# A change to a kernel

A Trainium2 kernel in Tile for eight cores. Each change is traced through the code before it is run; then its result is given, and at the end why.

## The reference

~~~python
import numpy as np
import jax
import jax.numpy as jnp
def _softmax(x, axis=-1):
    return jax.nn.softmax(x, axis=axis)
def _gelu(x):
    return jax.nn.gelu(x, approximate=True)
def _silu(x):
    return jax.nn.silu(x)
def _sigmoid(x):
    return jax.nn.sigmoid(x)
def _layernorm(x, axis=-1, eps=1e-5):
    m = jnp.mean(x, axis=axis, keepdims=True)
    v = jnp.var(x, axis=axis, keepdims=True)
    return (x - m) / jnp.sqrt(v + eps)
def _scatter_add(tgt, idx, src, axis=0):
    return tgt.at[idx].add(src)
def _segment_sum(src, seg, n):
    return jax.ops.segment_sum(src, seg, n)
kernel_name = 'mk_adj_resnorm_d2_adj_256_42c066'
def setup_float32(seed: int = 0):
    np.random.seed(seed)
    _w = jnp.asarray
    def _rec_inputs():
        import jax
        import jax.numpy as jnp
        _gk = jax.random.key(0)
        x = 7.22e-05 + 1 * jax.random.normal(jax.random.fold_in(_gk, 1), (16, 1024, 256), jnp.float32)
        _w = (1.0 + jnp.arange(1024, dtype=jnp.float32)) ** -0.5
        _w = _w / _w.mean()
        _pij = jnp.clip(0.00390625 * _w[:, None] * _w[None, :], 0.0, 1.0)
        _a = jax.random.uniform(jax.random.fold_in(_gk, 2), (16, 1024, 1024)) < _pij
        _af = _a.astype(jnp.float32)
        adj = _af
        return x, adj
    x, adj = _rec_inputs()
    def _L0_gnn_setup():
        import jax, jax.numpy as jnp
        import numpy as np
        EPS = 1e-05
        ALPHA = 0.2
        def _bn(x, gamma, beta):
            red = tuple(range(x.ndim - 1))
            mean = jnp.mean(x, axis=red, keepdims=True)
            var = jnp.mean(jnp.square(x - mean), axis=red, keepdims=True)
            return (x - mean) * jax.lax.rsqrt(var + EPS) * gamma + beta
        key = jax.random.key(0)
        ks = jax.random.split(key, 5)
        B, N, Fin, Fout = (32, 1024, 256, 256)
        h = jax.random.normal(ks[0], (B, N, Fin), dtype=jnp.float32)
        adj = (jax.random.uniform(ks[1], (B, N, N), dtype=jnp.float32) > 0.9).astype(jnp.float32)
        W = jax.random.normal(ks[2], (Fout, Fin), dtype=jnp.float32) * (1.0 / np.sqrt(Fin))
        a1 = jax.random.normal(ks[3], (Fout,), dtype=jnp.float32) * 0.1
        a2 = jax.random.normal(ks[4], (Fout,), dtype=jnp.float32) * 0.1
        return {'h': h, 'adj': adj, 'W': W, 'a1': a1, 'a2': a2, 'g1': jnp.ones((N,), jnp.float32), 'b1': jnp.zeros((N,), jnp.float32), 'g2': jnp.ones((N,), jnp.float32), 'b2': jnp.zeros((N,), jnp.float32), 'g3': jnp.ones((Fout,), jnp.float32), 'b3': jnp.zeros((Fout,), jnp.float32)}
    _L0_gnn_all = _L0_gnn_setup()
    _L0_gnn_in = {k: v for k, v in _L0_gnn_all.items() if k in ('W', 'a1', 'a2', 'g1', 'b1', 'g2', 'b2', 'g3', 'b3', )}
    del _L0_gnn_all
    def _L1_gnn_setup():
        import jax, jax.numpy as jnp
        import numpy as np
        B, N, F = (2, 2048, 256)
        OUT = 256
        H = 4
        NEG_SLOPE = 0.2
        key = jax.random.key(0)
        ks = jax.random.split(key, 10)
        inputs = jax.random.normal(ks[0], (B, N, F), dtype=jnp.float32)
        adj = jax.random.bernoulli(ks[1], 0.02, (B, N, N)).astype(jnp.float32)
        adj = jnp.maximum(adj, jnp.eye(N, dtype=jnp.float32)[None])
        adj_seq = jax.random.normal(ks[2], (B, N, N), dtype=jnp.float32)
        s = 1.0 / np.sqrt(F)
        W = jax.random.normal(ks[3], (H, F, OUT), dtype=jnp.float32) * s
        so = 1.0 / np.sqrt(OUT)
        w1 = jax.random.normal(ks[4], (H, OUT), dtype=jnp.float32) * so
        b1 = jnp.zeros((H,), dtype=jnp.float32)
        w2 = jax.random.normal(ks[5], (H, OUT), dtype=jnp.float32) * so
        b2 = jnp.zeros((H,), dtype=jnp.float32)
        alpha = jnp.full((H,), 0.5, dtype=jnp.float32)
        bias = jnp.zeros((H, OUT), dtype=jnp.float32)
        return {'inputs': inputs, 'adj': adj, 'adj_seq': adj_seq, 'W': W, 'w1': w1, 'b1': b1, 'w2': w2, 'b2': b2, 'alpha': alpha, 'bias': bias}
    _L1_gnn_all = _L1_gnn_setup()
    _L1_gnn_in = {k: v for k, v in _L1_gnn_all.items() if k in ('W', 'w1', 'b1', 'w2', 'b2', 'alpha', 'bias', )}
    del _L1_gnn_all
    return {
        "x": x,
        "adj": adj,
        "L0_gnn_W": _L0_gnn_in["W"],
        "L0_gnn_a1": _L0_gnn_in["a1"],
        "L0_gnn_a2": _L0_gnn_in["a2"],
        "L0_gnn_g1": _L0_gnn_in["g1"],
        "L0_gnn_b1": _L0_gnn_in["b1"],
        "L0_gnn_g2": _L0_gnn_in["g2"],
        "L0_gnn_b2": _L0_gnn_in["b2"],
        "L0_gnn_g3": _L0_gnn_in["g3"],
        "L0_gnn_b3": _L0_gnn_in["b3"],
        "L1_gnn_W": _L1_gnn_in["W"],
        "L1_gnn_w1": _L1_gnn_in["w1"],
        "L1_gnn_b1": _L1_gnn_in["b1"],
        "L1_gnn_w2": _L1_gnn_in["w2"],
        "L1_gnn_b2": _L1_gnn_in["b2"],
        "L1_gnn_alpha": _L1_gnn_in["alpha"],
        "L1_gnn_bias": _L1_gnn_in["bias"],
    }
def reference_float32(x, adj, L0_gnn_W, L0_gnn_a1, L0_gnn_a2, L0_gnn_g1, L0_gnn_b1, L0_gnn_g2, L0_gnn_b2, L0_gnn_g3, L0_gnn_b3, L1_gnn_W, L1_gnn_w1, L1_gnn_b1, L1_gnn_w2, L1_gnn_b2, L1_gnn_alpha, L1_gnn_bias):
    import jax
    import jax.numpy as jnp
    def _L0_gnn_ref(h, adj, W, a1, a2, g1, b1, g2, b2, g3, b3):
        import jax, jax.numpy as jnp
        import numpy as np
        EPS = 1e-05
        ALPHA = 0.2
        def _bn(x, gamma, beta):
            red = tuple(range(x.ndim - 1))
            mean = jnp.mean(x, axis=red, keepdims=True)
            var = jnp.mean(jnp.square(x - mean), axis=red, keepdims=True)
            return (x - mean) * jax.lax.rsqrt(var + EPS) * gamma + beta
        Wh = jnp.einsum('bnf,of->bno', h, W)
        ei = Wh @ a1
        ej = Wh @ a2
        att = ei[:, :, None] + ej[:, None, :]
        att = _bn(att, g1, b1)
        att = jnp.where(att >= 0, att, ALPHA * att)
        att = _bn(att, g2, b2)
        att = jax.nn.softmax(att, axis=2)
        att = att * adj
        h_prime = jnp.einsum('bij,bjo->bio', att, Wh)
        h_prime = _bn(h_prime, g3, b3)
        return jax.nn.elu(h_prime)
    def _L1_gnn_ref(inputs, adj, adj_seq, W, w1, b1, w2, b2, alpha, bias):
        import jax, jax.numpy as jnp
        import numpy as np
        B, N, F = (2, 2048, 256)
        OUT = 256
        H = 4
        NEG_SLOPE = 0.2
        bias_mat = -1000000000.0 * (1.0 - adj)
        coefs_adj = jax.nn.softmax(adj_seq, axis=-1)
        def head(Wh, w1h, b1h, w2h, b2h, ah, bh):
            fts = jnp.einsum('bnf,fo->bno', inputs, Wh)
            f1 = fts @ w1h + b1h
            f2 = fts @ w2h + b2h
            logits = f1[:, :, None] + f2[:, None, :]
            coefs_logits = jax.nn.softmax(jax.nn.leaky_relu(logits, NEG_SLOPE) + bias_mat, axis=-1)
            coefs = ah * coefs_logits + (1.0 - ah) * coefs_adj
            vals = jnp.einsum('bnm,bmo->bno', coefs, fts) + bh
            return jax.nn.elu(vals + inputs)
        outs = jax.vmap(head)(W, w1, b1, w2, b2, alpha, bias)
        return jnp.mean(outs, axis=0)
    x = _layernorm(x + _L0_gnn_ref(x, adj, L0_gnn_W, L0_gnn_a1, L0_gnn_a2, L0_gnn_g1, L0_gnn_b1, L0_gnn_g2, L0_gnn_b2, L0_gnn_g3, L0_gnn_b3), axis=-1)
    x = _layernorm(x + _L1_gnn_ref(x, adj, adj, L1_gnn_W, L1_gnn_w1, L1_gnn_b1, L1_gnn_w2, L1_gnn_b2, L1_gnn_alpha, L1_gnn_bias), axis=-1)
    return x
def setup_inputs():
    return {k: jnp.asarray(v).astype(jnp.bfloat16) for k, v in setup_float32(0).items()}
def reference(**inputs):
    out = reference_float32(**{k: v.astype(jnp.float32) for k, v in inputs.items()})
    return jax.tree.map(lambda v: v.astype(jnp.bfloat16), out)
~~~

## The kernel

This version passes the check below. Parts that the changes do not touch are left out, as marked.

~~~python
import concourse.bass as bass
import concourse.tile as tile
from concourse import mybir
from concourse.kernels.custom_comms.operand import get_peer_info
from concourse.libnrt import PhysicalAddress, logical_to_physical_core_id
from concourse.masks import make_identity
AF = mybir.ActivationFunctionType
OP = mybir.AluOpType
BF = mybir.dt.bfloat16
F32 = mybir.dt.float32
AX = mybir.AxisListType
N = 1024
NB = 2
NT = 8
F = 256
H = 4
EPS = 1e-5
BIG = 1e13
F1MAX = 36.0
def input_shard_spec():
    return {}
def exact_path(tc, ins, out, sv):
    nc = tc.nc
    V, G, S, T = nc.vector, nc.gpsimd, nc.scalar, nc.tensor
    MUL, ADD, SUB, MAX, MIN = OP.mult, OP.add, OP.subtract, OP.max, OP.min
    x, adj = ins["x"], ins["adj"]
    hd = nc.dram_tensor("hd", [16, N, F], F32)
    with tc.sbuf_pool(name="fc", bufs=1) as fc, tc.sbuf_pool(name="fw", bufs=2) as fw, tc.psum_pool(name="fp_", bufs=2) as fp:
        idb = fc.tile([128, 128], BF, name="idb")
        make_identity(nc, idb[:])
        idf = fc.tile([128, 128], F32, name="idf")
        V.tensor_copy(idf[:], idb[:])
        onf = fc.tile([128, 128], F32, name="onf")
        V.memset(onf[:], 1.0)
        mh = fc.tile([128, F], F32, name="mh")
        V.memset(mh[:], -0.5)
        def rowvec(nm, ap, n):
            t = fc.tile([128, n], BF, name=nm)
            nc.sync.dma_start(out=t[:], in_=ap.partition_broadcast(128))
            f = fc.tile([128, n], F32, name=nm + "f")
            V.tensor_copy(f[:], t[:])
            return f
# ... lines 43 to 52 left out
        om = fc.tile([128, H], F32, name="fom")
        V.tensor_scalar(om[:], al[:], -1.0, 1.0, MUL, ADD)
        W0 = fc.tile([128, 2, F], BF, name="fW0")
        nc.sync.dma_start(out=W0[:], in_=ins["L0_gnn_W"].rearrange("(ob p) f -> p ob f", p=128))
        W0T = fc.tile([128, 2, F], BF, name="fW0T")
        for kb in range(2):
            for ob in range(2):
                pt = fp.tile([128, 128], BF, name="ptb")
                T.transpose(pt[:], W0[:, ob, kb * 128 : (kb + 1) * 128], idb[:])
                V.tensor_copy(W0T[:, kb, ob * 128 : (ob + 1) * 128], pt[:])
        W1b = fc.tile([128, 2, H, F], BF, name="fW1b")
        W1 = fc.tile([128, 2, H, F], F32, name="fW1")
# ... lines 65 to 67 left out
        acc3 = fc.tile([128, 2, F], F32, name="acc3")
        V.memset(acc3[:], 0.0)
        def spread(dst, col):
            for q in range(2):
                pb = fp.tile([128, 512], F32, name="ps512")
                for k in range(4):
                    j = q * 4 + k
                    T.matmul(pb[:, k * 128 : (k + 1) * 128], col[:, j : j + 1].to_broadcast([128, 128]), idf[:], start=True, stop=True, skip_group_check=True)
                V.tensor_copy(dst[:, q * 512 : (q + 1) * 512], pb[:])
        sB = fc.tile([128, N], F32, name="sB")
        AB = fc.tile([128, N], F32, name="AB")
        DB = fc.tile([128, N], F32, name="DB")
# ... lines 80 to 82 left out
        def softmax_exp(dst, src):
            m = fw.tile([128, 2], F32, name="fm_")
            V.tensor_reduce(m[:, 0:1], src, AX.X, MAX)
            V.tensor_scalar(m[:, 0:1], m[:, 0:1], -1.0, None, MUL)
            S.activation(dst, src, AF.Exp, bias=m[:, 0:1])
            V.tensor_reduce(m[:, 1:2], dst, AX.X, ADD)
            V.reciprocal(m[:, 1:2], m[:, 1:2])
            return m[:, 1:2]
        def apply_rows(p, rhs):
            pT = fw.tile([128, NT, 128], F32, name="pT", bufs=1)
            for q in range(2):
                pb = fp.tile([128, 512], F32, name="ps512")
                for k in range(4):
                    j = q * 4 + k
                    T.transpose(pb[:, k * 128 : (k + 1) * 128], p[:, j * 128 : (j + 1) * 128], idf[:])
                V.tensor_copy(pT[:, q * 4 : q * 4 + 4, :].rearrange("p a b -> p (a b)"), pb[:])
            o = fp.tile([128, F], F32, name="po")
            for j in range(NT):
                T.matmul(o[:], pT[:, j, :], rhs[:, j, :], start=j == 0, stop=j == NT - 1)
            return o
        def elu(dst, u):
            e = fw.tile([128, F], F32, name="fe")
            V.tensor_scalar(e[:], u, 0.0, None, MIN)
            S.activation(e[:], e[:], AF.Exp)
            V.tensor_scalar(e[:], e[:], -1.0, None, ADD)
            V.tensor_tensor(dst, e[:], u, MAX)
        def layernorm(dst, v):
            st = fw.tile([128, 6], F32, name="fst")
            mv = fw.tile([128, 2], F32, name="fmv")
            V.bn_stats(st[:], v)
            V.bn_aggr(mv[:], st[:])
            V.tensor_scalar(mv[:, 1:2], mv[:, 1:2], EPS, None, ADD)
            G.tensor_tensor(mv[:, 1:2], mv[:, 1:2], mh[:, 0:1], OP.pow)
            V.tensor_scalar(dst, v, mv[:, 0:1], mv[:, 1:2], SUB, MUL)
        def rowdot(dst, a, w):
            t = fw.tile([128, F], F32, name="fdot")
            V.tensor_tensor(t[:], a, w, MUL)
            V.tensor_reduce(dst, t[:], AX.X, ADD)
        with tc.For_i(0, 16, 1) as b:
            xb = fw.tile([128, NT, F], BF, name="fxb", bufs=1)
            nc.sync.dma_start(out=xb[:], in_=x[bass.ds(b, 1)][0].rearrange("(t p) f -> p t f", p=128))
            ab = fw.tile([128, NT, N], BF, name="fab", bufs=1)
            nc.sync.dma_start(out=ab[:], in_=adj[bass.ds(b, 1)][0].rearrange("(t p) m -> p t m", p=128))
            xT = fw.tile([128, 2, N], BF, name="fxT", bufs=1)
            for t in range(NT):
                for kb in range(2):
                    pt = fp.tile([128, 128], BF, name="ptb")
                    T.transpose(pt[:], xb[:, t, kb * 128 : (kb + 1) * 128], idb[:])
                    V.tensor_copy(xT[:, kb, t * 128 : (t + 1) * 128], pt[:])
            Wh = fw.tile([128, NT, F], F32, name="fWh", bufs=1)
            ec = fw.tile([128, 2, NT], F32, name="fec")
            for t in range(NT):
                o = fp.tile([128, F], F32, name="po")
# ... lines 136 to 140 left out
            cc = fw.tile([128, NT], F32, name="fcc")
# ... lines 142 to 144 left out
            cB = fw.tile([128, N], F32, name="cB", bufs=1)
            spread(cB, cc)
            for t in range(NT):
                z = fw.tile([128, N], F32, name="fz")
                y = fw.tile([128, N], F32, name="fy")
# ... lines 150 to 156 left out
                hr = fw.tile([128, F], F32, name="fhr")
# ... lines 158 to 160 left out
                h2 = fw.tile([128, F], F32, name="fh2")
                V.tensor_tensor(h2[:], hr[:], hr[:], MUL)
                V.tensor_tensor(acc3[:, 1, :], acc3[:, 1, :], h2[:], ADD)
        tot = fp.tile([128, 512], F32, name="ps512")
        T.matmul(tot[:], onf[:], acc3[:].rearrange("p a b -> p (a b)"), start=True, stop=True)
        m3 = fc.tile([128, 2, F], F32, name="m3")
        s3 = fc.tile([128, 2, F], F32, name="s3_")
# ... lines 168 to 175 left out
        with tc.For_i(0, 16, 1) as b:
            xb = fw.tile([128, NT, F], BF, name="fxb", bufs=1)
            nc.sync.dma_start(out=xb[:], in_=x[bass.ds(b, 1)][0].rearrange("(t p) f -> p t f", p=128))
            ab = fw.tile([128, NT, N], BF, name="fab", bufs=1)
            nc.sync.dma_start(out=ab[:], in_=adj[bass.ds(b, 1)][0].rearrange("(t p) m -> p t m", p=128))
            hh = fc.tile([128, NT, F], F32, name="fhh")
            nc.sync.dma_start(out=hh[:], in_=hd[bass.ds(b, 1)][0].rearrange("(t p) f -> p t f", p=128))
            x1 = fc.tile([128, NT, F], F32, name="fx1")
            x1T = fc.tile([128, 2, N], F32, name="fx1T")
            acc = fc.tile([128, NT, F], F32, name="facc")
            V.memset(acc[:], 0.0)
            for t in range(NT):
                u = fw.tile([128, F], F32, name="fu")
                V.tensor_tensor(u[:], hh[:, t, :], s3[:, 0, :], MUL)
                V.tensor_tensor(u[:], u[:], s3[:, 1, :], ADD)
                v = fw.tile([128, F], F32, name="fv_")
# ... lines 192 to 194 left out
                pb = fp.tile([128, 512], F32, name="ps512")
# ... lines 196 to 198 left out
            for h in range(H):
                hs = slice(h * F, (h + 1) * F)
                ft = fc.tile([128, NT, F], F32, name="fft")
                fcx = fw.tile([128, 2, NT], F32, name="fcx")
                for t in range(NT):
                    o = fp.tile([128, F], F32, name="po")
# ... lines 205 to 211 left out
                f2B = fw.tile([128, N], F32, name="cB", bufs=1)
                spread(f2B, fcx[:, 1, :])
                for t in range(NT):
                    z = fw.tile([128, N], F32, name="fz")
                    y = fw.tile([128, N], F32, name="fy")
                    c = fw.tile([128, 1], F32, name="fcs")
# ... lines 218 to 224 left out
                    c2 = fw.tile([128, 1], F32, name="fcs2")
# ... lines 226 to 229 left out
                    u = fw.tile([128, F], F32, name="fu")
                    V.tensor_tensor(u[:], o[:], bi[:, hs], ADD)
                    V.tensor_tensor(u[:], u[:], x1[:, t, :], ADD)
                    v = fw.tile([128, F], F32, name="fv_")
                    elu(v[:], u[:])
                    V.tensor_tensor(acc[:, t, :], acc[:, t, :], v[:], ADD)
            ob = fw.tile([128, NT, F], BF, name="fob", bufs=1)
            for t in range(NT):
                v = fw.tile([128, F], F32, name="fv_")
# ... lines 239 to 241 left out
def kernel(tc, ins, outs):
    nc = tc.nc
    GRP = [list(range(8))]
    x, adj, out = ins["x"], ins["adj"], outs[0]
    import contextlib
    with contextlib.ExitStack() as outer, contextlib.ExitStack() as ctx:
# ... lines 248 to 256 left out
        ET = mybir.EngineType
        V, G, S, T = nc.vector, nc.gpsimd, nc.scalar, nc.tensor
        MUL, ADD, SUB, MAX, MIN = OP.mult, OP.add, OP.subtract, OP.max, OP.min
        pid = nc.sync.partition_id()
        first = [pid == 0, nc.scalar.partition_id() == 0]
        def mine(ap, b):
            return ap[bass.ds(pid * 2 + b, 1)]
        xT = l0p.tile([128, 2, NB, N], BF, name="xT", tag="xT")
        aT = l0p.tile([128, 4], BF, name="aT")
        W0 = l0p.tile([128, 2, F], BF, name="W0")
# ... lines 267 to 273 left out
        prm = l0p.tile([128, 128], BF, name="prm")
# ... lines 275 to 280 left out
        adjT = big.tile([128, NB, NT, N], BF, name="adjT")
        xn = l0b.tile([128, NB * NT, F], BF, name="xn")
        W1 = cst.tile([128, 2, H, F], BF, name="W1")
        w12 = l0p.tile([128, 2, H, F], BF, name="w12")
        hb = l0p.tile([128, 3, H], BF, name="hb")
        bias = cst.tile([128, H, F], BF, name="bias")
        def late_loads():
            q = nc.sync
            for h in range(H):
                q.dma_start(out=W1[:, :, h, :], in_=ins["L1_gnn_W"][h].rearrange("(kb p) o -> p kb o", p=128))
            for k, nm in enumerate(("L1_gnn_w1", "L1_gnn_w2")):
                q.dma_start(out=w12[:, k], in_=ins[nm].rearrange("h o -> (h o)").partition_broadcast(128).rearrange("p (h o) -> p h o", h=H))
            for k, nm in enumerate(("L1_gnn_alpha", "L1_gnn_b1", "L1_gnn_b2")):
                q.dma_start(out=hb[:, k], in_=ins[nm][:].partition_broadcast(128))
            q.dma_start(out=bias[:], in_=ins["L1_gnn_bias"].rearrange("h o -> (h o)").partition_broadcast(128).rearrange("p (h o) -> p h o", h=H))
            for b in range(NB):
                q.dma_start(out=xn[:, b * NT : (b + 1) * NT, :], in_=mine(x, b)[0].rearrange("(t p) f -> p t f", p=128))
        def load_adj(b):
            for jb in range(NT):
                nc.sync.dma_start_transpose(out=adjT[:, b, jb, :], in_=mine(adj, b)[0, :, jb * 128 : (jb + 1) * 128])
        ident = cst.tile([128, 128], BF, name="ident")
        make_identity(nc, ident[:])
        ones = cst.tile([128, 128], BF, name="ones")
        V.memset(ones[:], 1.0)
        mhalf = cst.tile([128, 16], F32, name="mhalf")
        V.memset(mhalf[:], -0.5)
        neg1 = cst.tile([128, 1], F32, name="neg1")
        V.memset(neg1[:], -1.0)
        identf = cst.tile([128, 128], F32, name="identf")
        V.tensor_copy(identf[:], ident[:])
        onesf = cst.tile([128, 128], F32, name="onesf")
        V.memset(onesf[:], 1.0)
        E3 = l0p.tile([128, NB * NT, 3], BF, name="E3")
        V.memset(E3[:, :, 0:1], 1.0)
        T3 = l0p.tile([128, NT, NB, 3], F32, name="T3")
        V.memset(T3[:, :, :, 0:1], float(N))
        def rsqrt(out_ap, in_ap, tmp):
            V.tensor_scalar(tmp, in_ap, EPS, None, ADD)
            G.tensor_tensor(out_ap, tmp, mhalf[:, 0 : in_ap.shape[-1]], OP.pow)
        def last(ap, n):
            if len(ap.shape) == 2:
                return ap.rearrange("p (t o) -> p t o", o=1).to_broadcast([ap.shape[0], ap.shape[1], n])
            return ap.rearrange("p t (b o) -> p t b o", o=1).to_broadcast([ap.shape[0], ap.shape[1], ap.shape[2], n])
        rc1 = l0p.tile([128, 8, 17], F32, name="rc1")
        rc2 = l0p.tile([128, 8, 16], F32, name="rc2")
        rc3 = l0p.tile([128, 8, 4], F32, name="rc3")
# ... lines 327 to 329 left out
        def ready(rc):
            cm = tc.collective(replica_groups=GRP, shared_outs=[rc], sems=1)
            cur.append((cm, cm.__enter__()))
        def exchange(rc, pay):
            cm, cc = cur.pop()
            cc.remote_dma_broadcast_einops(rc, pay, remote_sem=cc.sems[0], repeat="R p f -> S p R f")
            cc.wait_inc(cc.sems[0], 16, acquire=[rc])
            cm.__exit__(None, None, None)
        prmT = keep.tile([128, 36], F32, name="prmT")
        g1c, b1c, g2c, b2c = (prmT[:, 8 * k : 8 * k + 8] for k in range(4))
        g3c, b3c = prmT[:, 32:34], prmT[:, 34:36]
        v = l0p.tile([128, 2, 2], F32, name="v")
        vb = l0p.tile([128, 2, 128], BF, name="vb")
        v12 = l0p.tile([128, 2, 2], BF, name="v12")
        W0T = l0p.tile([128, 2, F], BF, name="W0T")
        Wh = l0p.tile([128, NB * NT, F], BF, name="Wh")
        eij = l0p.tile([128, NB * NT, 2], F32, name="eij")
# ... lines 347 to 349 left out
        ebc = pe.tile([128, NB, N], F32, name="ebc")
        ejp = pe.tile([128, NB * NT, 2], F32, name="ejp")
        vp = pe.tile([128, 2, 2], F32, name="vp", tag="m")
# ... lines 353 to 359 left out
        st = l0p.tile([128, NB, 2, 6], F32, name="st")
        mv = l0p.tile([128, NB, 2], F32, name="mv")
        esb = l0p.tile([128, NB, N], BF, name="esb")
        g = l0p.tile([128, NB, NT], F32, name="g")
        wtp = pe.tile([128, 2, F], BF, name="wtp", tag="tb0")
# ... lines 365 to 379 left out
        pay1 = l0p.tile([128, 17], F32, name="pay1")
        g2s = l0p.tile([128, NB, NT], F32, name="g2s")
# ... lines 382 to 388 left out
        pt = pe.tile([128, 128], BF, name="pt", tag="m")
# ... lines 390 to 396 left out
        T2 = l0p.tile([128, NB, 2], F32, name="T2")
# ... lines 398 to 403 left out
        for t2 in range(NT):
            wp = pe.tile([128, 2, F], F32, name="wp", tag=f"tb{t2 % 2}")
# ... lines 406 to 411 left out
        s1 = keep.tile([128, 17], F32, name="s1")
        V.tensor_reduce(s1[:], rc1[:].rearrange("p r f -> p f r"), AX.X, ADD)
        V.tensor_scalar(s1[:], s1[:], 1.0 / 16, None, MUL)
        var1 = l0p.tile([128, 8], F32, name="var1")
        tmp8 = l0p.tile([128, 8], F32, name="tmp8")
        sj = keep.tile([128, 8], F32, name="sj")
        cj = l0p.tile([128, NT, NB], F32, name="cj")
# ... lines 419 to 425 left out
        ss = l0p.tile([128, 8], F32, name="ss")
# ... lines 427 to 429 left out
        rs = l0p.tile([128, 8], F32, name="rs")
        th = l0p.tile([128, NT, NB], F32, name="th")
        thb = l0p.tile([128, NT, NB], BF, name="thb")
# ... lines 433 to 436 left out
        for b in range(NB):
            tbs.append(wk.tile([128, N], BF, name="tbs", tag="tbs"))
            for q in range(2):
                tb = pe.tile([128, 512], F32, name="tb", tag=f"tb{q}")
# ... lines 441 to 444 left out
        s2j = l0p.tile([128, 8], F32, name="s2j")
        c2 = l0p.tile([128, NT, NB], F32, name="c2")
        V.tensor_scalar(s2j[:], sj[:], 0.2, None, MUL)
        V.tensor_scalar(c2[:], cj[:], 0.2, None, MUL)
        L = big.tile([128, NB, NT, N], BF, name="L")
        zts = {}
        zz = Pp.tile([128, NT, N], BF, name="P")
        def lz(k):
            b, jb = divmod(k, NT)
            zts[k] = zz[:, k, :] if k < 8 else wk.tile([128, N], BF, name="zt", tag="zt", bufs=3)
            S.activation(zts[k][:], esb[:, b, :], AF.Identity, bias=c2[:, jb, b : b + 1], scale=s2j[:, jb : jb + 1])
        def lzp(k):
            b, jb = divmod(k, NT)
            zts[k] = wk.tile([128, N], BF, name="zt", tag="zt", bufs=3)
            G.tensor_scalar(zts[k][:], L[:, b, jb, :], 0.2, 0.0, MUL, ADD)
        def lz1(k, eng):
            b, jb = divmod(k, NT)
            eng.tensor_scalar(L[:, b, jb, :], esb[:, b, :], sj[:, jb : jb + 1], cj[:, jb, b : b + 1], MUL, ADD)
        def lmax(k):
            b, jb = divmod(k, NT)
            V.tensor_tensor(L[:, b, jb, :], L[:, b, jb, :], zts[k][:], MAX)
        pos = l0p.tile([128, 3, 8], F32, name="pos")
        CL = l0p.tile([128, NT, NB, 2], F32, name="CL")
        CQ = l0p.tile([128, NT, NB, 3], F32, name="CQ")
        KT = l0p.tile([128, NT, NB, 3], F32, name="KT")
        K2 = l0p.tile([128, 2, NT], F32, name="K2")
        scj = l0p.tile([128, NT, NB], F32, name="scj")
# ... lines 472 to 481 left out
        Sp = pe.tile([128, NT, NB, 3], F32, name="Sp", tag="m")
        npool = 0
        for b in range(NB):
            for ib in range(NT):
                t = b * NT + ib
                M = wk.tile([128, N], BF, name="M", tag="M", bufs=3)
# ... lines 488 to 505 left out
        pay2 = l0p.tile([128, 2, NT], F32, name="pay2")
# ... lines 507 to 519 left out
        s2 = l0p.tile([128, 2, NT], F32, name="s2")
        V.tensor_reduce(s2[:].rearrange("p s t -> p (s t)"), rc2[:].rearrange("p r f -> p f r"), AX.X, ADD)
        Aj = keep.tile([128, NT], F32, name="Aj")
        Dj = keep.tile([128, NT], F32, name="Dj")
        t8b = l0p.tile([128, NT], F32, name="t8b")
        t8c = l0p.tile([128, NT], F32, name="t8c")
# ... lines 526 to 539 left out
        h0 = l0b.tile([128, NB * NT, F], BF, name="h0")
        h0s = l0p.tile([128, NB * NT, F], BF, name="h0s", tag="xT")
        rden0 = l0p.tile([128, NB * NT], F32, name="rden0")
        emp = cst.tile([128, NB * NT], F32, name="emp")
        fm = cst.tile([128, 35], F32, name="fm")
        pay3 = l0p.tile([128, 4], F32, name="pay3")
        hbf = cst.tile([128, 3, H], F32, name="hbf")
        oma = cst.tile([128, H], F32, name="oma")
        b12 = cst.tile([128, 1, H], F32, name="b12")
        wf = l0p.tile([128, 2, 2, H], F32, name="wf")
        wf12 = cst.tile([128, 2, 2, H], BF, name="wf12")
        W1a = cst.tile([128, 2, H, F], BF, name="W1a")
        pa_ctx = tc.psum_pool(name="pa", bufs=1)
        pa = pa_ctx.__enter__()
        dps = pa.tile([128, NB * NT], F32, name="dps")
        nps = [pa.tile([128, 2, F], F32, name=f"n{k}") for k in range(7)]
        def evac(b, k, bank):
            sl = slice(b * NT + 2 * k, b * NT + 2 * k + 2)
            if b == 0 or k % 2 == 0:
                V.tensor_tensor(h0[:, sl, :], bank[:], last(rden0[:, sl], F), MUL)
            else:
                for q in range(2):
                    S.activation(h0[:, b * NT + 2 * k + q, :], bank[:, q, :], AF.Copy, scale=rden0[:, b * NT + 2 * k + q : b * NT + 2 * k + q + 1])
        def sq(b, k):
            sl = slice(b * NT + 2 * k, b * NT + 2 * k + 2)
            (V if b else G).tensor_tensor(h0s[:, sl, :], h0[:, sl, :], h0[:, sl, :], MUL)
# ... lines 566 to 570 left out
        scr = l0p.tile([128, F], BF, name="scr")
        def do_E(b):
            for jb in range(NT):
                S.activation(L[:, b, jb, :], adjT[:, b, jb, :], AF.Exp)
        def do_extra(n):
            for _ in range(n):
                if extra:
                    kb, q, h = extra.pop(0)
                    V.scalar_tensor_tensor(scr[:], W1[:, kb, h, :], 1.0, w12[:, q, h, :], MUL, MUL, accum_out=wf[:, kb, q, h : h + 1])
# ... lines 580 to 587 left out
        for b in range(NB):
            U = Pp.tile([128, NT, N], BF, name="P")
            if b == 1:
                banks = nps[4:7] + [pa.tile([128, 2, F], F32, name="n0")]
            else:
                banks = nps[0:4]
            for jb in range(NT):
                Y = L[:, b, jb, :]
# ... lines 596 to 620 left out
        sps = pa.tile([128, 4], F32, name="sps", tag="n1")
# ... lines 622 to 629 left out
        dgp = pa.tile([128, NB * NT], F32, name="dgp", tag="n2")
# ... lines 631 to 635 left out
        s3 = l0p.tile([128, 4], F32, name="s3")
        V.tensor_reduce(s3[:], rc3[:].rearrange("p r f -> p f r"), AX.X, ADD)
        V.tensor_scalar(s3[:], s3[:], 1.0 / (16 * N), None, MUL)
        t4 = l0p.tile([128, 2], F32, name="t4")
        t4b = l0p.tile([128, 2], F32, name="t4b")
        scsh = l0p.tile([128, 4], F32, name="scsh")
# ... lines 642 to 648 left out
        bc3 = l0b.tile([128, 2, F], BF, name="bc3")
        bp = pa.tile([128, 512], F32, name="bp", tag="n5")
# ... lines 651 to 661 left out
        x1f = big.tile([128, F + NB * NT * F], BF, name="x1")
        x1 = x1f[:, F:].rearrange("p (t f) -> p t f", f=F)
        G.memset(x1f[:, 0:F], 0.0)
        x1T = big.tile([128, 2, NB, N], BF, name="x1T")
        lnst = cst.tile([128, NB * NT, 6], F32, name="lnst")
        lnmv = cst.tile([128, NB * NT, 2], F32, name="lnmv")
        rstd = cst.tile([128, NB * NT], F32, name="rstd")
        rtmp = cst.tile([128, NB * NT], F32, name="rtmp")
        nmr = cst.tile([128, NB * NT], F32, name="nmr")
        us, as_, vs = {}, {}, {}
        def ln_a(grp):
            ts_ = slice(grp * 4, grp * 4 + 4)
            us[grp] = u = wk.tile([128, 4, F], BF, name="u0", tag="tbs")
            V.tensor_tensor(u[:], h0[:, ts_, :], bc3[:, 0:1, :].to_broadcast([128, 4, F]), MUL)
            V.tensor_tensor(u[:], u[:], bc3[:, 1:2, :].to_broadcast([128, 4, F]), ADD)
            as_[grp] = a = wk.tile([128, 4, F], BF, name="a0", tag="M", bufs=3)
            S.activation(a[:], u[:], AF.Exp, bias=neg1[:])
        def ln_b(grp):
# ... lines 680 to 683 left out
            vs[grp] = vv = wk.tile([128, 4, F], BF, name="vv", tag="zt", bufs=3)
# ... lines 685 to 693 left out
        def ln_c(grp):
            vv = vs[grp]
            ts_ = slice(grp * 4, grp * 4 + 4)
            if grp >= 2:
                V.scalar_tensor_tensor(nmr[:, ts_], lnmv[:, ts_, 0], -1.0, rstd[:, ts_], MUL, MUL)
            for k in range(4):
                t = grp * 4 + k
                if grp < 2 and k % 2:
                    V.tensor_scalar(x1[:, t, :], vv[:, k, :], lnmv[:, t, 0:1], rstd[:, t : t + 1], SUB, MUL)
                    continue
# ... lines 704 to 706 left out
            tp = lp.tile([128, 2, 512], BF, name="tp", tag="g")
# ... lines 708 to 713 left out
        r12 = cst.tile([128, NB * NT, 2, H], F32, name="r12")
        rdE = cst.tile([128, NB * NT], F32, name="rdE")
        cE = cst.tile([128, H, NB * NT], F32, name="cE")
        outt = x1
        PIECES = [(0, 0, 8), (1, 0, 4), (1, 4, 2), (1, 6, 2)]
        rec = [nc.dram_tensor(f"rec{k}", [8, 128, n * F + (F if k == 0 else 0)], BF) for k, (_, _, n) in enumerate(PIECES)]
        ald = nc.dram_tensor("ald", [NB, H, N], BF)
        fx, al, VW, VT, vwd, ev = {}, {}, {}, {}, {}, {}
        def do_f2(b):
            f2p = lp.tile([128, NT, 2, H], F32, name="f2p", tag="g")
            for jb in range(NT):
                for kb in range(2):
                    T.matmul(f2p[:, jb].rearrange("p q h -> p (q h)"), x1T[:, kb, b, jb * 128 : (jb + 1) * 128], wf12[:, kb].rearrange("p q h -> p (q h)"), start=kb == 0 and jb == 0, stop=kb == 1, skip_group_check=True)
            f2b = l1a.tile([128, NT, H], F32, name="f2b")
            V.tensor_tensor(f2b[:], f2p[:, :, 1, :], b12[:].to_broadcast([128, NT, H]), ADD)
# ... lines 729 to 731 left out
            a4 = l1a.tile([H, N], BF, name="a4")
            for ih in range(2):
                fa = lp.tile([H, 512], F32, name="fa", tag="g")
# ... lines 735 to 738 left out
        def do_alpha(b, h):
            al[b, h] = l1a.tile([128, N], BF, name="al", bufs=3)
            nc.sync.dma_start(out=al[b, h][:], in_=ald[b, h].partition_broadcast(128))
        def do_fts(b, hf):
            hs = (hf * 2, hf * 2 + 1)
            for h in hs:
                fx[b, h] = l1a.tile([128, NT, 257], BF, name="fx", bufs=4)
                G.tensor_copy(fx[b, h][:, :, 256], r12[:, b * NT : (b + 1) * NT, 0, h])
            for jb in range(NT):
                t = b * NT + jb
                fp = lp.tile([128, 2, F], F32, name="fp", tag="g")
                for kb in range(2):
                    T.matmul(fp[:].rearrange("p a b -> p (a b)"), x1T[:, kb, b, jb * 128 : (jb + 1) * 128], W1a[:, kb, hf * 2 : hf * 2 + 2, :].rearrange("p a b -> p (a b)"), start=kb == 0, stop=kb == 1)
                for k, h in enumerate(hs):
                    S.activation(fx[b, h][:, jb, 0:256], fp[:, k, :], AF.Copy, scale=r12[:, t, 0, h : h + 1])
        def do_VT(b):
            dE = lp.tile([128, NT], F32, name="dE", tag="g")
# ... lines 756 to 761 left out
            if b == 1:
                V.tensor_scalar(fm[:, 32:34], fm[:, 32:34], F1MAX, 1e30, OP.is_gt, MUL)
                V.tensor_reduce(fm[:, 34:35], r12[:].rearrange("p t q h -> p (t q h)"), AX.X, MAX)
                bad = cst.tile([128, 2], F32, name="bad")
                badb = cst.tile([128, 1], BF, name="badb")
# ... lines 767 to 773 left out
            VT[b] = l1a.tile([128, 2, N], BF, name="VT", bufs=2)
            for ih in range(2):
                for fb in range(2):
                    vp_ = lp.tile([128, 512], F32, name="vp_", tag="g")
# ... lines 778 to 783 left out
        def do_VW(b, h):
            VW[b, h] = l1b.tile([128, NT, F], BF, name="VW", bufs=3)
            for i2 in range(NT // 2):
                fp = lp.tile([128, 2, F], F32, name="fp", tag="g")
                for k in range(2):
                    ib = i2 * 2 + k
                    for kb in range(2):
                        T.matmul(fp[:, k, :], VT[b][:, kb, ib * 128 : (ib + 1) * 128], W1[:, kb, h, :], start=k == 0 and kb == 0, stop=kb == 1, skip_group_check=True)
                    t = b * NT + ib
                    if b and h >= 2:
                        V.scalar_tensor_tensor(VW[b, h][:, ib, :], fp[:, k, :], cE[:, h, t : t + 1], x1[:, t, :], MUL, ADD)
                    else:
                        ev[b, h] = S.activation(VW[b, h][:, ib, :], fp[:, k, :], AF.Copy, scale=cE[:, h, t : t + 1])
            if not (b and h >= 2):
                G.dma_start(out=VW[b, h][:], in_=x1[:, b * NT : (b + 1) * NT, :], accum_op=ADD)
            vwd[b, h] = G.dma_start(out=VW[b, h][:], in_=bias[:, h : h + 1, :].to_broadcast([128, NT, F]), accum_op=ADD)
        Pt = {}
        def do_P(b, h):
            if (b, h) in ((0, 2), (1, 1)):
                P = L[:, 0]
            elif (b, h) == (1, 2):
                P = L[:, 1]
            else:
                P = Pp.tile([128, NT, N], BF, name="P")
            Pt[b, h] = P
            for jb in (7, 0, 6, 1, 5, 2, 3, 4):
                t = b * NT + jb
                V.tensor_scalar(P[:, jb, :], al[b, h][:], r12[:, t, 1, h : h + 1], None, MAX)
                eng = G if jb >= 5 else V
                eng.tensor_tensor(P[:, jb, :], P[:, jb, :], adjT[:, b, jb, :], MUL)
        accs, fr = {}, {}
        def do_B(b, h, t0=0, nt=NT):
            P = Pt[b, h]
            if h == 0 and t0 == 0:
                accs[b] = l1b.tile([128, NT, F], BF, name="acc", bufs=1)
            acc = accs[b]
            gs = min(nt, 4)
            for g0 in range(t0, t0 + nt, gs):
                u1f = l1b.tile([128, 4, F], BF, name="u1", bufs=3)
                u1 = u1f[:, 0:gs, :]
                for ib0 in range(g0, g0 + gs, 2):
                    np_ = lpn.tile([128, 2, 512], F32, name="np_")
                    rdn = cst.tile([128, 2], F32, name="rdn", bufs=4)
# ... lines 827 to 836 left out
                eef = l1b.tile([128, 4, F], BF, name="ee", bufs=3)
# ... lines 838 to 842 left out
                else:
                    V.tensor_tensor(ee, ee, u1, MAX)
                    if h == H - 1 or b == 1:
                        V.tensor_tensor(acc[:, isl, :], acc[:, isl, :], ee, ADD)
                    else:
                        G.dma_start(out=acc[:, isl, :], in_=ee, accum_op=ADD)
                if h == H - 1:
                    ts_ = slice(b * NT + g0, b * NT + g0 + gs)
                    fvf = l1b.tile([128, 4, F], F32, name="fv", bufs=2)
                    fv = fvf[:, 0:gs, :]
                    V.scalar_tensor_tensor(fv, acc[:, isl, :], 1.0 / H, x1[:, ts_, :], MUL, ADD)
                    fr["fv0", g0] = fvf
        def ln0(g0, behind):
            fv = fr["fv0", g0]
            ts_ = slice(g0, g0 + 4)
            for k in range(4):
                V.bn_stats(lnst[:, g0 + k, :], fv[:, k, :])
            for k in range(4):
                V.bn_aggr(lnmv[:, g0 + k, :], lnst[:, g0 + k, :])
# ... lines 862 to 864 left out
            for k in range(4):
                t = g0 + k
                a = S.activation(outt[:, t, :], fv[:, k, :], AF.Identity, bias=nmr[:, t : t + 1], scale=rstd[:, t : t + 1])
                tc.add_manual_dep(a.ins, behind.ins.name, mybir.DependencyInfo(mybir.DependencyClass.NoSync, mybir.DependencyReason.DATA), reason="evacuations first")
        SEQ = [(1, 0), (1, 1), (2, 0), (2, 1), (3, 0), (3, 1), (1, 2), (2, 2), (3, 2), (1, 3), (2, 3), (3, 3)]
        LAST = len(SEQ) - 1
        def s_pe(s):
            h, p = SEQ[s]
            np_ = lpn.tile([128, 2, 512], F32, name="np_")
            fr["np", s] = np_
            for k in range(2):
                ib = 2 * p + k
                for jb in range(NT):
                    T.matmul(np_[:, k, 0:257], Pt[1, h][:, jb, ib * 128 : (ib + 1) * 128], fx[1, h][:, jb, :], start=jb == 0, stop=jb == NT - 1)
        def s_r(s):
            np_ = fr["np", s]
            rdn = cst.tile([128, 2], F32, name="rdn", bufs=4)
            fr["rdn", s] = rdn
            V.tensor_scalar(rdn[:], np_[:, :, 256], 1e-30, None, MAX)
            V.reciprocal(rdn[:], rdn[:])
        def s_a(s):
            h, p = SEQ[s]
            u1 = l1b.tile([128, 4, F], BF, name="u1", bufs=3)[:, 0:2, :]
            fr["u", s] = u1
            np_, rdn = fr["np", s], fr["rdn", s]
            for k in range(2):
                if s == LAST:
                    V.scalar_tensor_tensor(u1[:, k, :], np_[:, k, 0:256], rdn[:, k : k + 1], VW[1, h][:, 2 * p + k, :], MUL, ADD)
                else:
                    S.activation(u1[:, k, :], np_[:, k, 0:256], AF.Copy, scale=rdn[:, k : k + 1])
        def s_d(s):
            h, p = SEQ[s]
            u1 = fr["u", s]
            V.tensor_tensor(u1[:], u1[:], VW[1, h][:, 2 * p : 2 * p + 2, :], ADD)
        def s_x(s):
            ee = l1b.tile([128, 4, F], BF, name="ee", bufs=3)[:, 0:2, :]
            fr["e", s] = ee
            if s == LAST:
                for k in range(2):
                    S.activation(ee[:, k, :], fr["u", s][:, k, :], AF.Exp)
            else:
                S.activation(ee[:], fr["u", s][:], AF.Exp)
        def s_e(s):
            h, p = SEQ[s]
            ee, u1, acc = fr["e", s], fr["u", s], accs[1][:, 2 * p : 2 * p + 2, :]
            V.tensor_scalar(ee[:], ee[:], 1.0, -1.0, MIN, ADD)
            V.tensor_tensor(ee[:], ee[:], u1[:], MAX)
            if h < 3 and (h, p) not in ((2, 2), (2, 3)):
                G.tensor_tensor(acc, acc, ee[:], ADD)
            if (h, p) in ((2, 0), (2, 1), (1, 2), (1, 3)):
                if ("fvf", p // 2) not in fr:
                    fr["fvf", p // 2] = l1b.tile([128, 4, F], F32, name="fv", bufs=2)
                fv = fr["fvf", p // 2][:, (p % 2) * 2 : (p % 2) * 2 + 2, :]
                fr["fv", p] = fv
                G.tensor_scalar(fv[:], acc, 1.0 / H, 0.0, MUL, ADD)
                G.tensor_tensor(fv[:], fv[:], x1[:, NT + 2 * p : NT + 2 * p + 2, :], ADD)
        def s_v(s):
            h, p = SEQ[s]
            fv, ee = fr["fv", p], fr["e", s]
            V.scalar_tensor_tensor(fv[:], ee[:], 1.0 / H, fv[:], MUL, ADD)
        def s_f(s):
            h, p = SEQ[s]
            fv = fr["fv", p]
            t = NT + 2 * p
            for k in range(2):
                V.bn_stats(lnst[:, t + k, :], fv[:, k, :])
            for k in range(2):
                V.bn_aggr(lnmv[:, t + k, :], lnst[:, t + k, :])
            ts_ = slice(t, t + 2)
            V.tensor_scalar(rtmp[:, ts_], lnmv[:, ts_, 1], EPS, None, ADD)
            G.tensor_tensor(rstd[:, ts_], rtmp[:, ts_], mhalf[:, 0:2], OP.pow)
        def s_n(p, split):
            t = NT + 2 * p
            ts_ = slice(t, t + 2)
            fv = fr["fv", p]
            V.scalar_tensor_tensor(nmr[:, ts_], lnmv[:, ts_, 0], -1.0, rstd[:, ts_], MUL, MUL)
            for k in range(2):
                if k == 0 and split:
                    fr["last"] = V.tensor_scalar(outt[:, t, :], fv[:, 0, :], lnmv[:, t, 0:1], rstd[:, t : t + 1], SUB, MUL)
                else:
                    S.activation(outt[:, t + k, :], fv[:, k, :], AF.Identity, bias=nmr[:, t + k : t + k + 1], scale=rstd[:, t + k : t + k + 1])
        def tail():
            for s in range(LAST):
                s_pe(s)
                s_r(s)
                s_a(s)
                if s in (6, 7, 10):
                    s_f(s - 2)
                if s:
                    s_e(s - 1)
                s_d(s)
                s_x(s)
                if s in (5, 6, 8, 9):
                    s_v(s - 1)
                if s in (6, 7, 10):
                    s_n({6: 0, 7: 1, 10: 2}[s], False)
                if s == 7:
                    send(1)
            send(2)
            s_pe(LAST)
            s_r(LAST)
            s_a(LAST)
            s_x(LAST)
            s_e(LAST - 1)
            s_v(LAST - 1)
            s_e(LAST)
            s_v(LAST)
            s_f(LAST)
            s_n(3, True)
            send(3)
        gat = []
        def send(p):
            b, t0, nt = PIECES[p]
            if p == 0:
                gat.append(ctx.enter_context(tc.collective(replica_groups=GRP, shared_outs=[q[:] for q in rec], sems=len(PIECES))))
            cc = gat[0]
            for arm in tc.SwitchCoreId([ET.Pool], n=128):
                r = arm.logical % 8
                peers = [PhysicalAddress.from_phys(logical_to_physical_core_id(arm.logical - r + q)) for q in range(8)]
                info = get_peer_info(arm.pa, peers[0])
                if r or p == 0:
                    cc.remote_dma(
                        rec[p][r],
                        x1f[:, 0 if p == 0 else F + (b * NT + t0) * F : F + (b * NT + t0 + nt) * F],
                        remote_sem=cc.sems[p],
                        pid=info.peer_pid,
                        routing_id=info.peer_routing_id,
                        dma_engine_mask=info.peer_dma_mask,
                    )
                if r == 0:
                    n = sum(get_peer_info(q, arm.pa).peer_dma_mask.bit_count() for q in peers[(1 if p else 0) :])
                    cc.wait_inc(cc.sems[p], n, acquire=[rec[p][(1 if p else 0) :]])
            if p == 0:
                with nc.allow_non_contiguous_dma(reason="one flag a core"):
                    nc.sync.dma_start(out=flb[:, 1:8], in_=rec[0][1:8, 0, 0:1].rearrange("r o -> o r"), cond=first[0])
            q = p % 2
            rows = slice(t0 * 128, (t0 + nt) * 128)
            dmas = [
                (nc.sync, nc.scalar)[q].dma_start(
                    out=out[b, rows].rearrange("(t p) f -> p t f", p=128), in_=outt[:, b * NT + t0 : b * NT + t0 + nt, :], cond=first[q]
                )
            ]
            if nt > 2:
                for r in range(1, 8):
                    dmas.append(
                        nc.sync.dma_start(
                            out=out[r * 2 + b, rows].rearrange("(t p) f -> p t f", p=128),
                            in_=rec[p][r][:, (F if p == 0 else 0) :].rearrange("p (t f) -> p t f", f=F),
                            cond=first[0],
                        )
                    )
            else:
                for t in range(nt):
                    dmas.append(
                        (nc.sync, nc.scalar)[q].dma_start(
                            out=out.rearrange("(r b) n f -> b n r f", b=2)[b, (t0 + t) * 128 : (t0 + t + 1) * 128, 1:8, :],
                            in_=rec[p][1:8, :, t * F : (t + 1) * F].rearrange("r p f -> p r f"),
                            cond=first[q],
                        )
                    )
            if b == 0:
                for r, dma in enumerate(dmas):
                    tc.add_manual_dep(dma.ins, vwd[1, 1 if r < 1 else 3].ins.name, mybir.DependencyInfo(mybir.DependencyClass.Sync, mybir.DependencyReason.DATA), reason="stores behind loads")
        flb = cst.tile([1, 8], BF, name="flb")
        flf = cst.tile([1, 1], F32, name="flf")
        fli = cst.tile([1, 1], mybir.dt.int32, name="fli")
# ... lines 1031 to 1079 left out
        bps = lp.tile([128, 1], F32, name="bps", tag="g")
# ... lines 1081 to 1087 left out
        do_VW(1, 3)
        send(0)
        with tc.manual_schedule(engines={ET.PE, ET.Activation, ET.DVE}):
            tail()
        i1 = V.tensor_reduce(flf[:], flb[:], AX.X, MAX)
        tc.add_manual_dep(i1.ins, fr["last"].ins.name, mybir.DependencyInfo(mybir.DependencyClass.NoSync, mybir.DependencyReason.DATA), reason="after the last piece")
# ... lines 1094 to 1099 left out
~~~

## The check

Each version is built for the chip and then run in the instruction-level simulator with its race detector on. The run must end, and the outputs must be finite and agree with the reference within bounds. A version can fail by a data race, a semaphore race, a deadlock, NaN or inf, wrong values, a read of memory that it has not written, or a refusal by the build. The simulator fills memory that was never written with NaN and refuses most reads of bytes that still belong to an earlier tile. Tile gives a tile its slot at its first write; tiles of one tag take their slots in the order in which the code first writes them, while other ready work may be reordered; a deadlock over slots is found when the kernel is built.

## Change 1, to the kernel above

~~~diff
--- before.py
+++ after.py
@@ -715,7 +715,7 @@
         rdE = cst.tile([128, NB * NT], F32, name="rdE")
         cE = cst.tile([128, H, NB * NT], F32, name="cE")
         outt = x1
-        PIECES = [(0, 0, 8), (1, 0, 4), (1, 4, 2), (1, 6, 2)]
+        PIECES = [(0, 0, 8), (1, 0, 2), (1, 2, 2), (1, 4, 2), (1, 6, 2)]
         rec = [nc.dram_tensor(f"rec{k}", [8, 128, n * F + (F if k == 0 else 0)], BF) for k, (_, _, n) in enumerate(PIECES)]
         ald = nc.dram_tensor("ald", [NB, H, N], BF)
         fx, al, VW, VT, vwd, ev = {}, {}, {}, {}, {}, {}
@@ -866,7 +866,7 @@
                 t = g0 + k
                 a = S.activation(outt[:, t, :], fv[:, k, :], AF.Identity, bias=nmr[:, t : t + 1], scale=rstd[:, t : t + 1])
                 tc.add_manual_dep(a.ins, behind.ins.name, mybir.DependencyInfo(mybir.DependencyClass.NoSync, mybir.DependencyReason.DATA), reason="evacuations first")
-        SEQ = [(1, 0), (1, 1), (2, 0), (2, 1), (3, 0), (3, 1), (1, 2), (2, 2), (3, 2), (1, 3), (2, 3), (3, 3)]
+        SEQ = [(h, p) for p in range(4) for h in (1, 2, 3)]
         LAST = len(SEQ) - 1
         def s_pe(s):
             h, p = SEQ[s]
@@ -909,19 +909,22 @@
             ee, u1, acc = fr["e", s], fr["u", s], accs[1][:, 2 * p : 2 * p + 2, :]
             V.tensor_scalar(ee[:], ee[:], 1.0, -1.0, MIN, ADD)
             V.tensor_tensor(ee[:], ee[:], u1[:], MAX)
-            if h < 3 and (h, p) not in ((2, 2), (2, 3)):
-                G.tensor_tensor(acc, acc, ee[:], ADD)
-            if (h, p) in ((2, 0), (2, 1), (1, 2), (1, 3)):
-                if ("fvf", p // 2) not in fr:
+            if h == 1 and p < 3:
+                G.tensor_scalar(ee[:], ee[:], 1.0 / H, 0.0, MUL, ADD)
+                G.tensor_tensor(fr["fv", p][:], fr["fv", p][:], ee[:], ADD)
+        def s_v0():
+            for p in range(4):
+                if p % 2 == 0:
                     fr["fvf", p // 2] = l1b.tile([128, 4, F], F32, name="fv", bufs=2)
                 fv = fr["fvf", p // 2][:, (p % 2) * 2 : (p % 2) * 2 + 2, :]
                 fr["fv", p] = fv
-                G.tensor_scalar(fv[:], acc, 1.0 / H, 0.0, MUL, ADD)
+                G.tensor_scalar(fv[:], accs[1][:, 2 * p : 2 * p + 2, :], 1.0 / H, 0.0, MUL, ADD)
                 G.tensor_tensor(fv[:], fv[:], x1[:, NT + 2 * p : NT + 2 * p + 2, :], ADD)
         def s_v(s):
             h, p = SEQ[s]
             fv, ee = fr["fv", p], fr["e", s]
-            V.scalar_tensor_tensor(fv[:], ee[:], 1.0 / H, fv[:], MUL, ADD)
+            for k in range(2) if s == LAST else (slice(0, 2),):
+                V.scalar_tensor_tensor(fv[:, k, :], ee[:, k, :], 1.0 / H, fv[:, k, :], MUL, ADD)
         def s_f(s):
             h, p = SEQ[s]
             fv = fr["fv", p]
@@ -948,19 +951,18 @@
                 s_pe(s)
                 s_r(s)
                 s_a(s)
-                if s in (6, 7, 10):
+                if s >= 2 and SEQ[s - 2][0] == 3:
                     s_f(s - 2)
                 if s:
                     s_e(s - 1)
                 s_d(s)
                 s_x(s)
-                if s in (5, 6, 8, 9):
+                if s and (SEQ[s - 1][0] > 1 or s == 10):
                     s_v(s - 1)
-                if s in (6, 7, 10):
-                    s_n({6: 0, 7: 1, 10: 2}[s], False)
-                if s == 7:
-                    send(1)
-            send(2)
+                if s >= 2 and SEQ[s - 2][0] == 3:
+                    p = SEQ[s - 2][1]
+                    s_n(p, False)
+                    send(p + 1)
             s_pe(LAST)
             s_r(LAST)
             s_a(LAST)
@@ -971,7 +973,7 @@
             s_v(LAST)
             s_f(LAST)
             s_n(3, True)
-            send(3)
+            send(4)
         gat = []
         def send(p):
             b, t0, nt = PIECES[p]
@@ -1087,6 +1089,7 @@
         do_P(1, 3)
         do_VW(1, 3)
         send(0)
+        s_v0()
         with tc.manual_schedule(engines={ET.PE, ET.Activation, ET.DVE}):
             tail()
         i1 = V.tensor_reduce(flf[:], flb[:], AX.X, MAX)
~~~

### Trace

1. Hunks in the diff's order.
 - `PIECES` grows from four entries to five. Batch 1 is now cut into tiles 0-1, 2-3, 4-5, 6-7. This changes `rec` (five DRAM tensors), the collective's `sems=len(PIECES)`, and the row and `x1f` indices in `send`.
 - `SEQ` becomes p-major: s = 3p + h - 1, with LAST still 11.
 - `s_e` loses the accumulation into `acc`. For h = 1 and p < 3 it scales `ee` on GpSimd and adds it to `fv`.
 - The new `s_v0` allocates both `fv` tiles (tag `fv`, bufs=2) and fills them from `accs[1]` and `x1`.
 - `s_v` splits per k at LAST.
 - `tail` gets new conditions for `s_f`, `s_v`, `s_n` and `send(p + 1)`; the final piece becomes `send(4)`.
 - `s_v0()` is called after `send(0)` and before the manual schedule.

2. Pieces against tiles. `send(p + 1)` uses `PIECES[p + 1]` = (1, 2p, 2). Its source is `x1f[:, F + (8 + 2p) * F : F + (8 + 2p + 2) * F]`, which is `outt` tiles 8+2p and 9+2p. `s_n(p, ...)` writes t = NT + 2p and t+1, the same two tiles. `send(4)` is (1, 6, 2), tiles 14-15, written by `s_n(3, True)`. `rec[1]` is now [8, 128, 512], and the remote source is 512 columns wide. Every byte of batch 1 is sent once.

3. Output stores. Pieces 1 to 4 now all have nt = 2, so each takes the `else` branch. For piece 1, t = 0 and 1 give rows 0:128 and 128:256, from `rec[1][1:8, :, 0:256]` and `[..., 256:512]`. The shapes agree as [128, 7, 256] on both sides. For piece 2, t0 = 2 gives rows 256:512. Core 0's own rows come from `outt[:, 8 + t0 : 10 + t0, :]`. Rows 0-1023 of batch 1 are covered without overlap.

4. Sum for each p: are all four heads added exactly once? `s_v0` sets fv = acc/4 + x1, where `acc` holds only head 0 because no printed line now adds later heads to it. The h = 0 write in `do_B` is partly left out.
 - p = 0: s = 0 is h 1. `s_e(0)` at trip 1 scales `ee` by 1/4 on GpSimd and adds it. At trip 1 `SEQ[0][0] > 1` is false, so `s_v(0)` is skipped. `s_v(1)` runs at trip 2 and `s_v(2)` at trip 3.
 - p = 1: s = 3, 4, 5 behave likewise at trips 4, 5, 6. p = 2: s = 6, 7, 8 at trips 7, 8, 9.
 - p = 3: s = 9 is h 1 with p = 3, so `p < 3` is false and GpSimd adds nothing. At trip 10 the clause `s == 10` runs `s_v(9)`. After the loop come `s_v(10)` and `s_v(11)`.
 Each head appears once with weight 1/4. Scaling a bf16 number by 1/4 is exact apart from underflow, so rounding is no worse than in the old bf16 `acc`.

5. Statistics after the sum. `s_f(s - 2)` runs when `SEQ[s - 2][0] == 3`, at s = 4, 7, 10, for s-2 = 2, 5, 8. The last `s_v` for that p came one trip earlier (3, 6, 9). At s = 10, `s_f(8)` finishes p = 2 while `s_v(9)` writes p = 3, which is the other half of `fvf` 1. `s_n(p)` follows `s_f` in the same trip and reads `rstd` through Tile's dependency on the GpSimd pow. p = 3 gets `s_f(LAST)` after `s_v(LAST)`. The order holds.

6. Who writes `fr["fv", p]` before the first read? `s_v0` writes all four keys in Python before `tail()`, so `s_e(0)` finds the name. The GpSimd `tensor_scalar` covers 2 × 256 columns of each view before the `tensor_tensor` reads it, so no unwritten byte is met. `accs[1]` must exist by then. The call to `do_B(1, 0)` is in lines left out, but the old and new `SEQ` both start at h = 1, so head 0 of batch 1 is not produced inside `tail`, and `s_v0` sits immediately before it.

7. Can the earlier first write of the `fv` tiles deadlock over two slots? The earlier holders are the two tiles from `do_B` for b = 0, h = 3, released after `ln0`, whose reads end with the activations into `outt`. `send(0)` sends those `outt` tiles, and `tail` contains no `ln0`, so these readers precede `s_v0` in the code. The two new tiles then take both slots, and no further `fv` tile is allocated in `tail`. No wait points forward.

8. `x1` and `outt` are the same tile. Could `s_n(0)` at trip 4 overwrite `x1` tile 8 before a reader? `s_v0` reads x1 tiles 8-15 earlier in the code, as do `do_VW(1, h)` and its accumulating DMA. Tile records a write after a read, so the ACT writes wait for the GpSimd reads. This closes.

9. Slots `ee` and `u1`, three each. `ee(3)` needs `ee(0)` free. Its readers are `V` in `s_e(0)` and now also the two GpSimd instructions, all traced at trip 1, while `s_x(3)` is at trip 3. ACT may wait for GpSimd there, on earlier instructions only. `ee(11)` needs `ee(8)`, last read by `s_v(8)` at trip 9. `u1(11)` needs `u1(8)`, last read in `s_e(8)` at trip 9. `np_` and `rdn` keep one tile per s with the same lifetime. For `VW`, bufs=3, heads 1, 2 and 3 of batch 1 stay live together, and head 0's user is `do_B(1, 0)`. None of these waits runs backwards.

10. Engine queues. `send(1)` and `send(3)` now put `nc.scalar.dma_start` reads of `rec` in the middle of ACT's manual order, at trips 4 and 10. On core 0 each waits for the Pool `cc.wait_inc`. Is there a cycle? For p ≥ 1 core 0 sends nothing, so the Pool waits only for peers 1-7. Those cores only issue `remote_dma` on their own `outt` and execute no `wait_inc`, so they never wait for core 0's progress in `tail`. Core 0's ACT and Pool stall and then go on. Pool work traced after the send, such as the `s_e(6)` adds or the `s_f` pow, is not an input to that wait. The added delay costs time, not progress.

11. Semaphores. `sems=5` gives `cc.sems[0..4]`, and each is used by exactly one piece. `n` sums the DMA-mask bits of peers 1-7 for that piece, and only that piece's remote DMAs raise it. No semaphore is shared by two pieces, so one piece's increments cannot meet another's wait. The Trainium skill (overview) gives 256 per core, and one more is a small growth.

12. Legality. The new GpSimd operands `ee`, `fv`, `acc` and `x1` are all in SBUF, which respects the PSUM page's rule that GpSimd cannot touch PSUM. At LAST, `fv[:, k, :]` with integer k is a [128, 256] view for all three operands; otherwise `slice(0, 2)` gives [128, 2, 256]. The conditional expression parses as the loop's iterable. A bf16 and fp32 mix on GpSimd already occurs with `x1`. V's read-modify-write of `fv` after GpSimd's is a tracked dependency, as is consecutive V work, for which the VectorE page of the Trainium skill requires a semaphore; Tile supplies these.

13. Weighing. No certain fault was found. The riskiest new access is the GpSimd add into `fr["fv", p]` interleaved with V's `s_v`. It is closed by the traced order `s_e(s - 1)` before the next trip's `s_v`, on the same tile bytes. The next riskiest is ACT's mid-tail read of `rec`, closed by `acquire=[rec[p][1:]]` with a semaphore of its own. What remains open lies in left-out lines and in how the builder treats a fifth piece. The forecast is a pass.

Verdict before the run: it passes the check (chance of passing: 83 in 100).

### Result

The version passed the check.

## Why change 1 passed

A near version gave wrong values:

~~~text
AssertionError: relative error 3.535872e-01 > 2e-2
assert 0.3535872029432691 < 0.02
~~~

From that version to this one:

~~~diff
--- before.py
+++ after.py
@@ -952,5 +952,5 @@
                 s_r(s)
                 s_a(s)
-                if s >= 5 and SEQ[s - 2][0] == 3:
+                if s >= 2 and SEQ[s - 2][0] == 3:
                     s_f(s - 2)
                 if s:
@@ -960,5 +960,5 @@
                 if s and (SEQ[s - 1][0] > 1 or s == 10):
                     s_v(s - 1)
-                if s >= 5 and SEQ[s - 2][0] == 3:
+                if s >= 2 and SEQ[s - 2][0] == 3:
                     p = SEQ[s - 2][1]
                     s_n(p, False)
~~~

The delicate place is the tail's schedule of finished pieces. With `SEQ` p-major, head 3 of p = 0, 1, 2 sits at s = 2, 5, 8. `if s >= 2 and SEQ[s - 2][0] == 3:` therefore fires at trips 4, 7 and 10, and p = 3 is done after the loop with `send(4)`. Each p gets `s_f`, `s_n(p, False)` and `send(p + 1)` once, after its last `s_v` at trips 3, 6 and 9. The rule comes from the code: nothing else normalizes, sends or stores those tiles.

The near version's `s >= 5` skips trip 4 only. Then `s_f(2)`, `s_n(0, False)` and `send(1)` never happen, so tiles 8 and 9 are not normalized and rows 0:256 of each core's second batch are never stored. That is 256 of the 2048 rows a core owns, or 1/8 of the output. If those rows stay zero, the relative error is about sqrt(1/8) = 0.35355, against the message's 0.35359; the zero content is likely, since the message does not locate the rows. `s >= 2` brings trip 4 back.

The five-way `PIECES` matches: `send(p + 1)` carries tiles 8 + 2p and 9 + 2p, which `s_n(p, ...)` wrote.

On a chip. No chip run of this version is shown, and a pass in the simulator leaves that open.

The trace in hindsight. The forecast was right. Steps 2, 3 and 5 decided it: rows covered without overlap, and `s_f` at s = 4, 7, 10. The first of these trips is the one the near version loses.

Step 10 is false where it says "each waits for the Pool `cc.wait_inc`" and "Core 0's ACT and Pool stall and then go on": `cc.wait_inc` as called executes nothing and holds no engine. Later accesses to `rec[p][1:]` wait for the count, and the Pool does not stall there.

Step 11 is false for piece 0 where it says `n` sums peers 1-7: `peers[(1 if p else 0) :]` then counts core 0 too, which sends to itself. Step 4's "no printed line now adds later heads to it" overlooks the add in `do_B`, which would run for any later head if `do_B(1, h)` were called; those calls are left out.

Steps 4, 6 and 7 rested partly on left-out lines: `do_B`'s write of head 0, its call, and where `ln0` is called. The pass settles for the simulator the doubt over a fifth piece and the early `fv` tiles.

To carry over. When a loop's work order and its output pieces are re-cut together, list the trips on which each finish-and-send condition fires and check that every piece is finished and sent exactly once, the first one included.
